# A change to a kernel

A Trainium2 kernel in raw Bass. Each change is traced through the code before it is run; then its result is given, and at the end why.

## The inputs

From the reference program:

~~~python
kernel_name = 'mk_metaformer_d2_conv_nhwc768_r2_d189d4'
~~~

The reference program's inputs, by name, type and shape:

~~~text
x: float32 [1, 32, 32, 384]
L0_conv_qkv_w: float32 [384, 1152]
L0_conv_qkv_b: float32 [1152]
L0_conv_proj_w: float32 [384, 384]
L0_conv_proj_b: float32 [384]
L0_conv_rel_pos_h: float32 [63, 32]
L0_conv_rel_pos_w: float32 [63, 32]
L0_ffn_Wr: float32 [384, 8]
L0_ffn_br: float32 [8]
L0_ffn_Wgu: float32 [8, 384, 768]
L0_ffn_bgu: float32 [8, 768]
L0_ffn_Wd: float32 [8, 384, 384]
L0_ffn_bd: float32 [8, 384]
L1_conv_w_qkv: float32 [640, 384]
L1_conv_w_out: float32 [384, 384]
L1_ffn_Wg_s: float32 [1, 384, 768]
L1_ffn_Wu_s: float32 [1, 384, 768]
L1_ffn_Wd_s: float32 [1, 768, 384]
L1_ffn_Wg_r: float32 [8, 384, 768]
L1_ffn_Wu_r: float32 [8, 384, 768]
L1_ffn_Wd_r: float32 [8, 768, 384]
L1_ffn_W_router: float32 [384, 8]
L1_ffn_expert_bias: float32 [8]
~~~

## The kernel

This version passes the check below. Parts that the changes do not touch are left out, as marked.

~~~python
from contextlib import ExitStack
import concourse.bass as bass
from concourse import mybir
F32 = mybir.dt.float32
F32R = mybir.dt.float32r
I32 = mybir.dt.int32
U32 = mybir.dt.uint32
ACT = mybir.ActivationFunctionType
ALU = mybir.AluOpType
AX = mybir.AxisListType
P = 128
GRID = 32
T = GRID * GRID
NT = T // P
C = 384
KC = C // P
D = 32
G = P // D
QK_SCALE = D ** -0.5
REL_SCALE = D ** 0.5
BANK = 512
HALF = T // BANK
WIN = 7
MASKED = -float(2 ** 100)
E = 8
# ... lines 26 to 31 left out
        self.eng, self.sem, self.n, self.off = eng, sem, 0, None
    def value(self):
        return self.n if self.off is None else self.off + self.n
    def wait(self, ins):
        self.n += 1
        ins.then_inc(self.sem, 1)
        self.eng.wait_ge(self.sem, self.value())
    def enter(self, turn, per_turn):
        self.first, self.per = self.n, per_turn
# ... lines 41 to 47 left out
        self.layer, self.I, self.slots = layer, inner, slots
        self.IC = inner // P
        self.blocks = ROUTED_BLOCKS
        self.blocks_before = layer * ROUTED_BLOCKS
def build(nc, x, qkv_w, qk_b, v_b, proj_w, proj_b, rel_both, Wr0, br0, Wgu0, bgu0, Wd0, bd0,
          w_qkv1, w_out1, Wg_s, Wu_s, Wd_s, Wg_r, Wu_r, Wd_r, Wr1, br1, out):
    ctx = ExitStack()
    base = [nc.sbuf_base + (-nc.sbuf_base) % 64]
# ... lines 56 to 65 left out
    with ctx:
        def sem(name):
            return ctx.enter_context(nc.semaphore(name))
        X = sb("X", [P, NT, C])
        lane = base[0]
        Xn = sb("Xn", [P, NT, C])
        expS = nc.alloc_sbuf_tensor_at("expS", [P, 4, 2 * BANK], F32, offset=lane)
        k_part0 = nc.alloc_sbuf_tensor_at("k_part0", [P, 2, 2, T], F32R, offset=lane)
        base[0] = lane + 4 * 4 * 2 * BANK
        XnT = sb("XnT", [P, KC, T])
        ident = sb("ident", [P, P])
        before = sb("before", [P, P])
        ones = sb("ones", [P, P])
        stats = sb("stats", [P, NT, 6])
        mv = sb("mv", [P, NT, 2])
        var_eps = sb("var_eps", [P, NT])
        std = sb("std", [P, NT])
        rstd = sb("rstd", [P, NT])
        router_w = sb("router_w", [P, 2, KC, E])
        router_b = sb("router_b", [P, 2])
        mask_const = nc.alloc_sbuf_tensor_at("mask_const", [P, T], F32, offset=base[0])
        logits_t = sb("logits_t", [P, T])
# ... lines 88 to 91 left out
        logits = sb("logits", [P, NT, E])
        top8 = sb("top8", [P, NT, 8])
        top8i = sb("top8i", [P, NT, 8], U32)
# ... lines 95 to 122 left out
        nmax = sb("nmax", [P, KC, G * NT])
        nmax_part = sb("nmax_part", [P, 2, G, NT // HALF])
        attT = XnT
        arena = base[0]
        STACK = 4 * G * T
# ... lines 128 to 135 left out
        PARTS = 4 * KC * 6 * T
        QA = [[at("QA00", [P, G, T], PARTS, F32R), at("QA01", [P, G, T], 0, F32R)]]
        KS = [[at("KS00", [P, G, T], PARTS + STACK, F32R), at("KS01", [P, G, T], STACK, F32R)]]
        QB = [[at("QB00", [P, G, T], PARTS + 2 * STACK, F32R), at("QB01", [P, G, T], 2 * STACK, F32R)]]
# ... lines 140 to 143 left out
        Wproj = [at("Wproj0", [P, KC, C], PARTS + 3 * STACK)]
# ... lines 145 to 180 left out
        base[0] = shared_base
# ... lines 182 to 186 left out
        PS = ctx.enter_context(nc.psum_tensor("PS", [P, 8, BANK], F32))
# ... lines 188 to 195 left out
        const_in = sem("const_in")
# ... lines 197 to 202 left out
        wproj_in = sem("wproj_in")
        x_biased = sem("x_biased")
# ... lines 205 to 209 left out
        dve_step = sem("dve_step")
        pool_step = sem("pool_step")
        var_ready = sem("var_ready")
        std_ready = sem("std_ready")
        xn_ready = sem("xn_ready")
        xT_psum = sem("xT_psum")
        xT_act = sem("xT_act")
        xT_dve = sem("xT_dve")
# ... lines 218 to 220 left out
        parts_stored = sem("parts_stored")
        k_stored = sem("k_stored")
        a_in = [sem("a_in0"), sem("a_in1")]
        b_in = [sem("b_in0"), sem("b_in1")]
# ... lines 225 to 228 left out
        max_done = sem("max_done")
# ... lines 230 to 235 stand in the diff
        added_dve = sem("added_dve")
        added_pool = sem("added_pool")
        sums_psum = sem("sums_psum")
        weighted_copied = sem("weighted_copied")
        sums_copied = sem("sums_copied")
        inverted = sem("inverted")
        normalised = sem("normalised")
        proj_psum = sem("proj_psum")
        proj_dve = sem("proj_dve")
        xs_zeroed = sem("xs_zeroed")
        zero_ready = sem("zero_ready")
        logits_psum = sem("logits_psum")
        logits_act = sem("logits_act")
        route_psum = sem("route_psum")
# ... lines 250 to 261 left out
        shared_psum = sem("shared_psum")
# ... lines 263 to 284 left out
        B_DMAS = [[16, 4, 4], [5, 5, 4]]
        W_LOAD = [16 * 4, 16 * 3]
        W_BEFORE = [0, E * W_LOAD[0]]
        PARTS_STORED = KC - 1
        K_DMAS = 2 * G
        def placed(dmas, layer, c):
            return 16 * sum(dmas[la][ch] for la in range(2) for ch in range(KC)
                            if (la, ch) <= (layer, c) and ch % 2 == c % 2)
# ... lines 293 to 304 left out
        EARLY_JOBS = [KC, KC + 1]
# ... lines 306 to 326 left out
        def rel_views(kind, lo, a, bank):
            src = PS[:, bank, 0:4 * KC * GRID].rearrange("p (r c n) -> p c r n", r=4, c=KC)
# ... lines 329 to 331 left out
        U = [len(units(0)), len(units(1))]
        PV_BEFORE = [0, KC * U[0]]
        TILES = G * NT // HALF
        BLOCKS = KC * HALF
        def pieces(hb):
            return TILES * HALF if 0 < hb < BLOCKS else TILES
# ... lines 338 to 344 stand in the diff
            return (0, T) if layer == 0 else (max(qt - 1, 0) * P, min(qt + 2, NT) * P)
        def pieces_at(hb, v):
            n, count = TILE_UNITS[hb // BLOCKS], pieces(hb)
            return range(count * v // n, count * (v + 1) // n) if v < n else range(0)
        def exp_tile(layer, c, u):
            n = (U[0] * c + u) % 3 if layer == 0 else u % 2
            return expS2[:, :, :] if n == 2 else expS[:, 2 * n:2 * n + 2, :]
# ... lines 352 to 363 stand in the diff
            return hb // HALF % KC, j // (NT // HALF), hb % HALF * (NT // HALF) + j % (NT // HALF)
        def piece_place(hb, i):
            if hb % BLOCKS == 0:
# ... lines 367 to 534 left out
        def _(pool):
# ... lines 536 to 583 left out
            for layer in range(2):
                if layer == 0:
                    pool.wait_ge(bias_in, 16 * 2)
                    pool.wait_ge(xn_ready, NT)
                    pool.tensor_tensor(X[:, :, :], X[:, :, :],
                                       p_bias[:, :].rearrange("p (a c) -> p a c", a=1).broadcast_to([P, NT, C]),
                                       ALU.add).then_inc(x_biased, 1)
                    for t in range(NT):
                        pool.wait_ge(v_copied, t + 1)
                        pool.tensor_tensor(V[:, t, :], V[:, t, :], v_bias[:, :], ALU.add).then_inc(v_biased, 1)
                if layer:
                    pool.wait_ge(job_dve, job_number(1, "k", 0))
                    for dst, src in ((KS[1][0][0:D], k_part(1, 0, False)), (KS[1][0][3 * D:P], k_part(1, 0, True))):
                        for g in range(G):
                            pool.dma_start(dst[:, g, :].bitcast(F32), src[D * g:D * g + D].bitcast(F32)).then_inc(k_in[1], 16)
# ... lines 599 to 605 stand in the diff
                        pool.wait_ge(sums_psum, hb - 1)
                    if v > 1:
                        pool.wait_ge(added_pool, adds_through(hb, v) - 1)
                    for pair in range(2):
# ... lines 610 to 612 left out
                        heads = slice(g0 % 2 * BANK, 2 * BANK)
                        acc = exp_acc[:, hb % 2, g0:2 * pair + 2, :].rearrange("p g n -> p (g n)")
                        pool.wait_ge(exp_done, 2 * (PER_HALF * hb + v) + pair + 1)
                        older = exp_tile(0, c, u - 1)[:, pair, heads] if v == 1 else acc
                        last = pool.tensor_tensor(acc, older, exp_tile(0, c, u)[:, pair, heads], ALU.add)
                    last.then_inc(added_pool, 1)
                def normalise(hb, cuts):
                    n = BANK // cuts
                    sums, weighted = norm_buffers(hb)
                    pool.wait_ge(weighted_copied, hb + 1)
                    for i in range(cuts):
                        pool.wait_ge(inverted, normalised_before(hb) + i + 1)
                        at_half = hb % HALF * BANK + i * n
                        pool.tensor_tensor(attT[:, hb // HALF % KC, at_half:at_half + n], weighted[:, i * n:(i + 1) * n],
                                           sums[:, i * n:(i + 1) * n], ALU.mult).then_inc(normalised, 1)
                for hb in range(BLOCKS * layer, BLOCKS * (layer + 1)):
# ... lines 629 to 635 stand in the diff
                pool.wait_ge(sums_psum, BLOCKS * (layer + 1))
                def load_weights(gate_up, down, dst_gu, dst_d, done):
                    for n, src in enumerate(gate_up):
                        width = 2 * m.I // len(gate_up)
                        pool.dma_start(dst_gu[:, :, n * width:(n + 1) * width],
                                       src.rearrange("(k p) n -> p k n", p=P)).then_inc(done, 16)
                    pool.dma_start(dst_d, down.rearrange("(k p) n -> p k n", p=P)).then_inc(done, 16)
                def expert(e, slot):
# ... lines 644 to 646 left out
                    if layer == 0:
                        pool.dma_start(bgu[:, slot, :], bgu0[bass.ds(e, 1)].rearrange("a n -> (a n)").partition_broadcast(P)).then_inc(w_in, 16)
# ... lines 649 to 655 stand in the diff
                    expert(q, q)
                if layer:
                    for f in range(m.IC):
# ... lines 659 to 664 left out
                for k in range(TOP):
                    for t in range(NT):
                        pool.indirect_dma_start(
                            xs[:, :], bass.IndirectOffsetOnAxis(ap=row_i[:, k, t:t + 1], axis=0),
# ... lines 669 to 675 stand in the diff
                    done = pool.value_load(end_i[layer][0:1, bass.ds(q, 1)], min_val=1, max_val=m.blocks)
                    pool.wait_ge(w_in, (q * W_LOAD[layer] + W_BEFORE[layer]))
                    pool.wait_ge(y_dve, done + m.blocks_before)
                    expert(q, q % m.slots)
                for par in range(2):
                    pool.wait_ge(y_stored[par], 16 * (layer + 1) * ((m.blocks + 1 - par) // 2))
                for t in range(NT):
                    if t >= 4 or layer:
                        pool.wait_ge(added, NT * layer + max(t - 3, 0))
                    for k in range(TOP):
                        pool.indirect_dma_start(
                            got[:, t % 4, k, :], None, ys[:, :],
# ... lines 688 to 709 stand in the diff
                if layer == 0:
                    act.wait_ge(qk_bias_in, 16)
                for n, (kind, a, b) in enumerate(jobs(layer)):
                    act.wait_ge(job_psum, JOBS[0] * layer + n + 1)
                    bank = job_bank(layer, n)
                    cols = slice(b * BANK, (b + 1) * BANK)
                    if kind == "q":
# ... lines 717 to 720 left out
                        else:
                            act.activation(q_part(1, a, False)[:, cols], PS[:, bank, :], ACT.Copy).then_inc(hi_act, 1)
                        continue
                    if kind == "k":
# ... lines 725 to 729 left out
                        else:
                            act.activation(k_part(1, a, False)[:, cols], PS[:, bank, :], ACT.Copy).then_inc(hi_act, 1)
                        continue
# ... lines 733 to 745 stand in the diff
                def unit_exp(c, unit, lo, hi, pair):
                    act.wait_ge(score_psum, unit * 2 + (2 * base + c * (2 * U[layer]) + pair + 1))
                    number = c * U[layer] + unit
                    if pair == 0 and layer:
                        act.wait_ge(pv_done, base + number - 1)
# ... lines 751 to 757 stand in the diff
                    act.activation(exp_tile(layer, c, unit)[:, pair, :].rearrange("p (b n) -> p b n", b=2)[:, :, lo:hi],
                                   PS[:, 2 * pair:2 * pair + 2, lo:hi], ACT.Exp, scale=QK_SCALE).then_inc(exp_done, 1)
# ... lines 760 to 763 left out
                def buffers_free(hb):
                    kept = 2 if layer == 0 else 1
                    if hb >= kept:
                        act.wait_ge(normalised, normalised_before(hb - kept + 1))
                def copy_weighted(hb):
                    c, half = hb // HALF % KC, hb % HALF
                    act.wait_ge(pv_done, base + U[layer] * c + U[layer] // 2 * (half + 1))
# ... lines 771 to 782 stand in the diff
                for c in range(KC):
                    for unit, (half, kt, lo, hi) in enumerate(units(layer)):
                        v = unit % per_half
# ... lines 786 to 799 stand in the diff
                def round_weights(chunks):
# ... lines 801 to 805 left out
                for half in range(HALF):
                    cols = slice(half * BANK, (half + 1) * BANK)
                    if layer:
                        if half:
                            act.wait_ge(xT_dve, 2 * (2 * layer + 2))
                        for kc in range(KC):
# ... lines 812 to 818 stand in the diff
                act.wait_ge(gap_ready, layer + 1)
                act.activation(weight[:, 1, :], gap[:, :], ACT.Exp).then_inc(exp_gap, 1)
                if layer:
                    round_weights(range(3, m.IC))
                o = m.blocks_before
                if layer:
                    for n in range(HALF * m.IC):
                        act.wait_ge(shared_psum, n + 1)
# ... lines 827 to 862 left out
                all_blocks(act, step)
# ... lines 864 to 885 stand in the diff
                if t % (NT // 2) == NT // 2 - 1:
                    st.wait(last)
            for layer in range(2):
# ... lines 889 to 896 left out
                for n, (kind, a, b) in enumerate(jobs(layer)):
                    bank = job_bank(layer, n)
                    cols = slice(b * BANK, (b + 1) * BANK)
# ... lines 900 to 911 left out
                def maxima(hb, some):
                    for i in some:
# ... lines 914 to 917 left out
                        if hb == 0:
                            src, dst = PS[:, bank:bank + 2, :], nmax[:, c, NT * g + qt:NT * g + qt + 1]
                        elif layer == 0:
                            src, dst = PS[:, bank, :], nmax_part[:, i % HALF, g, qt % (NT // HALF):qt % (NT // HALF) + 1]
                        else:
                            src, dst = PS[:, bank, 0:hi - lo], nmax[:, c, NT * g + qt:NT * g + qt + 1]
                        dve.tensor_reduce(dst, src, axis=AX.XY if hb == 0 else AX.X,
                                          op=ALU.max, negate=True).then_inc(max_done, 1)
                def merge(hb):
                    c, half = hb // HALF % KC, hb % HALF
                    dst = nmax[:, c, :].rearrange("p (g h n) -> p g h n", g=G, h=HALF)[:, :, half, :]
# ... lines 929 to 975 stand in the diff
                        cols = slice(half * BANK, (half + 1) * BANK)
                        for kc in range(KC):
                            dve.wait_ge(xn_hi_ready, KC * half + kc + 1)
# ... lines 979 to 991 stand in the diff
                for k in range(TOP):
                    last = dve.tensor_tensor(chosen[:, k],
                                             iota_e[:, :].rearrange("p (a e) -> p a e", a=1).broadcast_to([P, NT, E]),
                                             top_f[:, :, k:k + 1].broadcast_to([P, NT, E]), ALU.is_equal)
                st.wait(last)
                dve.tensor_tensor(picked[:, :, :], chosen[:, 0], chosen[:, 1], ALU.add).then_inc(picked_ready, 1)
                dve.wait_ge(exp_gap, layer + 1)
                st.wait(dve.tensor_scalar(weight[:, 0, :], weight[:, 1, :], 1.0, None, ALU.add))
                st.wait(dve.reciprocal(weight[:, 0, :], weight[:, 0, :]))
# ... lines 1001 to 1005 left out
                for r, shift in enumerate((1, 2, 4)):
                    src, dst = tile_cum[r], tile_cum[r + 1]
# ... lines 1008 to 1119 left out
        def _(pe):
            pe.wait_ge(ident_ready, 1)
            def run_jobs(layer, first, end):
                pe.wait_ge(wq_in[layer], 16)
                for n, (kind, a, b) in list(enumerate(jobs(layer)))[first:end]:
                    bank = job_bank(layer, n)
                    if layer == 0 and n >= LATE_JOBS + 2:
                        evacuated(pe, layer, n - 2)
                    elif n >= 8:
                        evacuated(pe, layer, n - 8)
                    if kind in ("q", "k"):
                        if layer == 0 and kind == "k" and (a, b) == (0, 0):
                            pe.wait_ge(wk_in, 16)
                        col = (0 if kind == "q" else C) + a * P
                        for kc in range(KC):
                            last = pe.matmul(PS[:, bank, :], Wqkv[layer][:, kc, col:col + P], XnT[:, kc, b * BANK:(b + 1) * BANK],
                                             start=kc == 0, stop=kc == KC - 1)
                    else:
                        if a == 0 and kind == "relh":
                            evacuated(pe, layer, HALF * KC - 1)
                            pe.wait_ge(rel_ready, 1)
                        for r in range(4):
                            i = 4 * a + r
                            rhs = (q32[:, :, i * GRID:(i + 1) * GRID] if kind == "relh" else
                                   q32[:, :, :].rearrange("p c (h w) -> p c h w", w=GRID)[:, :, :, i])
                            table = rel_diff[:, i] if kind == "relh" else relw_bd[:, i:i + GRID, :]
                            last = pe.matmul(PS[:, bank, r * KC * GRID:(r + 1) * KC * GRID].rearrange("p (c n) -> p c n", c=KC),
                                             table.rearrange("p j g -> p (j g)"), rhs, start=r == 0, stop=r == 3, skip_group_check=True)
# ... lines 1148 to 1173 stand in the diff
                v_col, v_width = (2 * C, C) if layer == 0 else (C + P, P)
                njobs = len(jobs(layer))
# ... lines 1176 to 1186 left out
                def max_piece(hb, i):
# ... lines 1188 to 1192 left out
                    if hb % BLOCKS == 0:
                        if i >= 3:
# ... lines 1195 to 1201 stand in the diff
                        last = pe.matmul(PS[:, bank + (k - lo) // BANK, 0:n], QA[layer][c % 2][:, g, qt * P:(qt + 1) * P],
                                         KS[layer][c % 2][:, g, k:k + n], start=True, stop=True)
                    last.then_inc(max_psum, 1)
                def maxima_rows(hb):
                    if 0 < hb < BLOCKS:
# ... lines 1207 to 1224 stand in the diff
                        g = 2 * pair + j
                        keys = KS[layer][c % 2][:, g, kt * P:(kt + 1) * P]
                        queries = slice(half * BANK + lo, half * BANK + hi)
# ... lines 1228 to 1232 left out
                def probabilities(c, u, g):
                    half, kt, lo, hi = units(layer)[u]
                    return exp_tile(layer, c, u)[:, g // 2, (g % 2) * BANK + lo:(g % 2) * BANK + hi]
                def weighted(c, u):
                    half, kt, lo, hi = units(layer)[u]
                    first, last_one = u % (U[layer] // 2) == 0, (u + 1) % (U[layer] // 2) == 0
                    pe.wait_ge(exp_done, 2 * (PV_BEFORE[layer] + U[layer] * c + u + 1))
                    if first and (layer or c or half):
                        pe.wait_ge(weighted_copied, 2 * (KC * layer + c) + half)
                    for g in range(G):
                        vcol = P * c + D * g if layer == 0 else D * g
                        last = pe.matmul(PS[D * g:D * g + D, 6, lo:hi], V[:, kt, vcol:vcol + D], probabilities(c, u, g),
                                         start=first, stop=last_one, skip_group_check=True)
                    last.then_inc(pv_done, 1)
                def sums(c, u):
                    half, kt, lo, hi = units(layer)[u]
                    first, last_one = u % (U[layer] // 2) == 0, (u + 1) % (U[layer] // 2) == 0
                    if first:
                        pe.wait_ge(sums_copied, 2 * (KC * layer + c) + half)
                    for g in range(G):
                        last = pe.matmul(PS[D * g:D * g + D, 7, lo:hi], ones[:, 0:D], probabilities(c, u, g),
                                         start=first, stop=last_one, skip_group_check=True)
                    if last_one:
# ... lines 1256 to 1273 stand in the diff
                for i in range(TILES):
                    max_piece(first_block, i)
# ... lines 1276 to 1283 left out
                for c in range(KC):
                    for u in range(U[layer]):
                        half, v = u // (U[layer] // 2), u % (U[layer] // 2)
                        coming = first_block + HALF * c + half + 1
                        last_block = coming == first_block + BLOCKS
                        some = [] if last_block else list(pieces_at(coming, v))
                        per = 2 if layer == 0 else 1
                        if some and some[0] == 0 and half == 1:
                            pe.wait_ge(a_in[(c + 1) % 2], placed(A_DMAS, layer, c + 1))
# ... lines 1293 to 1297 left out
                        if v == ROWS_AT[layer] and not last_block:
                            maxima_rows(coming)
                        if after[0] < KC:
# ... lines 1301 to 1306 stand in the diff
                        elif v == 1 and (c or half):
# ... lines 1308 to 1329 stand in the diff
                    pe.matmul(PS[:, 7, 0:NT * E], before[:, :], pk, start=True, stop=True)
                    pe.matmul(PS[:, 7, NT * E:2 * NT * E], ones[:, :], pk, start=True, stop=True).then_inc(rank_psum, 1)
# ... lines 1332 to 1334 left out
                else:
                    for n in range(HALF * m.IC):
                        half, f = n // m.IC, n % m.IC
                        cols = slice(half * BANK, (half + 1) * BANK)
# ... lines 1339 to 1440 left out
~~~

## The check

Each version is built for the chip and then run in the instruction-level simulator with its race detector on. The run must end, and the outputs must be finite and agree with the reference within bounds. A version can fail by a data race, a semaphore race, a deadlock, NaN or inf, wrong values, a read of memory that it has not written, or a refusal by the build. The simulator fills memory that was never written with NaN and refuses most reads of bytes that still belong to an earlier tile.

## Change 1, to the kernel above

~~~diff
--- before.py
+++ after.py
@@ -230,6 +230,7 @@
         max_merged = sem("max_merged")
         nmax_psum = sem("nmax_psum")
         nmax_act = sem("nmax_act")
+        nmax_dve = sem("nmax_dve")
         score_psum = sem("score_psum")
         exp_done = sem("exp_done")
         pv_done = sem("pv_done")
@@ -338,7 +339,6 @@
         def max_before(hb):
             return sum(pieces(n) for n in range(hb))
         TAIL_CUTS = 4
-        SUMS_AT = [2, 0]
         TILE_UNITS = [6, 3]
         ROWS_AT = [6, 3]
         def keys_of(layer, qt):
@@ -352,12 +352,28 @@
         def norm_buffers(hb):
             return (sum_exp2, weighted_exp2) if hb < BLOCKS and hb % 2 else (sum_exp, weighted_exp)
         PER_HALF = U[0] // HALF
+        POOL_ALL = 4
+        DIRECT = 2
         def adds_of(hb):
-            return PER_HALF - 1 if hb < BLOCKS - 1 else PER_HALF - 2
+            return PER_HALF - 1 if hb < BLOCKS - 1 else PER_HALF - 1 - DIRECT
         def adds_through(hb, v):
             return sum(adds_of(n) for n in range(hb)) + min(max(v, 1), adds_of(hb))
-        def dve_heads(hb):
-            return 1 if hb < BLOCKS - 1 else 2
+        def dve_adds_through(hb, v):
+            skipped = lambda n: POOL_ALL if n < BLOCKS - 1 else 0
+            return (sum(adds_of(n) - skipped(n) for n in range(hb))
+                    + max(min(max(v, 1), adds_of(hb)) - skipped(hb), 0))
+        def dve_heads(hb, v):
+            if hb == BLOCKS - 1:
+                return 2
+            return 0 if v <= POOL_ALL else 1
+        PROJ_V = [{5: (0, 1), 6: (2, 3)}, {3: (0, 1), 4: (2, 3)}]
+        RESIDUAL_V = [{6: (0, 1), 7: (2, 3)}, {4: (0, 1)}]
+        RECIP_V = [6, 4]
+        RECIP_V_LAST = [2, 1]
+        NORM_V_LAST = 3
+        PROJ_BANK = [4, 5, 4, 5, 0, 1, 2, 3]
+        def xt_bank(n, half, kc):
+            return ([4, 5, 6], [7, 0, 1])[half][kc] if n % 2 else 3 * half + kc
         def normalised_before(hb):
             return (BLOCKS - 1 + TAIL_CUTS) * (hb // BLOCKS) + hb % BLOCKS
         def tile_of(hb, j):
@@ -599,7 +615,7 @@
                 def accumulate(hb, v):
                     if v == 0 or v > adds_of(hb):
                         return
-                    c, u, first = hb // HALF, hb % HALF * PER_HALF + v, dve_heads(hb)
+                    c, u, first = hb // HALF, hb % HALF * PER_HALF + v, dve_heads(hb, v)
                     if v == 1 and hb == 0:
                         pool.wait_ge(parts_stored, 16 * PARTS_STORED)
                     if v == 1 and hb >= 2:
@@ -629,7 +645,9 @@
                     if layer == 0:
                         for v in range(PER_HALF):
                             accumulate(hb, v)
-                    if hb > BLOCKS * layer:
+                            if hb == BLOCKS - 1 and v == NORM_V_LAST:
+                                normalise(hb - 1, 1)
+                    if hb > BLOCKS * layer and hb != BLOCKS - 1:
                         normalise(hb - 1, 1)
                 normalise(BLOCKS * (layer + 1) - 1, TAIL_CUTS)
                 m = moes[layer]
@@ -649,7 +667,7 @@
                         pool.dma_start(bd[:, slot, :], bd0[bass.ds(e, 1)].rearrange("a n -> (a n)").partition_broadcast(P)).then_inc(w_in, 16)
                 if layer:
                     load_weights([Wg_s, Wu_s], Wd_s, shared_gu[:, :, :], shared_d[:, :, :], shared_in)
-                early = 1 if layer else m.slots
+                early = 1 if layer else m.slots - 1
                 for q in range(early):
                     if q:
                         pool.wait_ge(w_in, W_BEFORE[layer] + q * W_LOAD[layer])
@@ -669,7 +687,8 @@
                             Xn[:, t, :], None).then_inc(scattered, 16)
                 for q in range(early, m.slots):
                     pool.wait_ge(w_in, W_BEFORE[layer] + q * W_LOAD[layer])
-                    pool.wait_ge(shared_psum, HALF * m.IC)
+                    if layer:
+                        pool.wait_ge(shared_psum, HALF * m.IC)
                     expert(q, q)
                 pool.wait_ge(tables_ready, layer + 1)
                 with pool.Fori(m.slots, E) as q:
@@ -688,22 +707,23 @@
                             bass.IndirectOffsetOnAxis(ap=row_i[:, k, t:t + 1], axis=0)).then_inc(got_in[t % 4], 16)
         @block.scalar
         def _(act):
+            def root(n, half):
+                act.wait_ge(var_ready, 2 * n + half + 1)
+                tiles = slice(NT // 2 * half, NT // 2 * (half + 1))
+                act.activation(std[:, tiles], var_eps[:, tiles], ACT.Sqrt).then_inc(std_ready, 1)
             def ln_and_transposes(n):
-                def root(half):
-                    act.wait_ge(var_ready, 2 * n + half + 1)
-                    tiles = slice(NT // 2 * half, NT // 2 * (half + 1))
-                    act.activation(std[:, tiles], var_eps[:, tiles], ACT.Sqrt).then_inc(std_ready, 1)
                 def copy(half, kc):
                     act.wait_ge(xT_psum, 6 * n + 3 * half + kc + 1)
-                    act.activation(XnT[:, kc, half * BANK:(half + 1) * BANK], PS[:, 3 * half + kc, :],
+                    act.activation(XnT[:, kc, half * BANK:(half + 1) * BANK], PS[:, xt_bank(n, half, kc), :],
                                    ACT.Copy).then_inc(xT_act, 1)
-                root(0)
-                if n % 2:
-                    root(1)
+                if n % 2 == 0:
+                    root(n, 0)
+                else:
+                    root(n, 1)
                 for kc in range(KC):
                     copy(0, kc)
                 if n % 2 == 0:
-                    root(1)
+                    root(n, 1)
                 copy(1, 0)
             for layer in range(2):
                 ln_and_transposes(2 * layer)
@@ -733,13 +753,12 @@
                     dst, src = rel_views(kind, False, a, bank)
                     act.activation(dst, src, ACT.Copy).then_inc(hi_act, 1)
                 base = PV_BEFORE[layer]
-                def copy_rows(c, half, pair):
+                def copy_rows(c, half):
                     hb = BLOCKS * layer + HALF * c + half
-                    if pair == 0:
-                        act.wait_ge(nmax_psum, hb + 1)
-                        act.wait_ge(b_in[c % 2], placed(B_DMAS, layer, c))
+                    act.wait_ge(nmax_psum, 2 * hb + 1)
+                    act.wait_ge(b_in[c % 2], placed(B_DMAS, layer, c))
                     rows = 1 if layer == 0 else D
-                    for g in (2 * pair, 2 * pair + 1):
+                    for g in range(2):
                         last = act.activation(QB[layer][c % 2][D:D + rows, g, half * BANK:(half + 1) * BANK],
                                               PS[D * g:D * g + rows, 4, :], ACT.Copy)
                     last.then_inc(nmax_act, 1)
@@ -751,7 +770,7 @@
                     elif pair == 0 and number >= 3:
                         hb, v = divmod(number - 3, PER_HALF)
                         act.wait_ge(pv_done, number - 2)
-                        act.wait_ge(added_dve, adds_through(hb, v))
+                        act.wait_ge(added_dve, dve_adds_through(hb, v))
                         act.wait_ge(added_pool, adds_through(hb, v))
                     elif pair == 0 and number == 2:
                         act.wait_ge(parts_stored, 16 * PARTS_STORED)
@@ -771,12 +790,11 @@
                     buffers_free(hb)
                     act.activation(norm_buffers(hb)[1][:, :], PS[:, 6, :], ACT.Copy).then_inc(weighted_copied, 1)
                 def copy_sums(hb):
-                    act.wait_ge(sums_psum, hb + 1)
+                    act.wait_ge(pv_done, base + U[layer] * (hb // HALF % KC) + U[layer] // 2 * (hb % HALF + 1))
                     buffers_free(hb)
                     act.activation(norm_buffers(hb)[0][:, :], PS[:, 7, :], ACT.Copy).then_inc(sums_copied, 1)
                 act.activation(warm[:, :], ones[:, 0:1], ACT.Exp)
-                copy_rows(0, 0, 0)
-                copy_rows(0, 0, 1)
+                copy_rows(0, 0)
                 if layer == 0:
                     act.wait_ge(k_stored, 16 * 2)
                 per_half = U[layer] // HALF
@@ -786,14 +804,16 @@
                         next_rows = v == per_half - 1 and HALF * c + half + 1 < BLOCKS
                         for pair in range(2):
                             unit_exp(c, unit, lo, hi, pair)
-                            if next_rows:
-                                copy_rows(c + half, 1 - half, pair)
+                            if next_rows and pair == 0:
+                                copy_rows(c + half, 1 - half)
                         hb = BLOCKS * layer + HALF * c + half
                         if v == 0 and (c or half):
                             copy_weighted(hb - 1)
-                        if v == SUMS_AT[layer] and (c or half):
+                        if layer and v == 0 and (c or half):
                             copy_sums(hb - 1)
-                copy_sums(BLOCKS * (layer + 1) - 1)
+                root(2 * layer + 1, 0)
+                if layer:
+                    copy_sums(BLOCKS * (layer + 1) - 1)
                 copy_weighted(BLOCKS * (layer + 1) - 1)
                 m = moes[layer]
                 ln_and_transposes(2 * layer + 1)
@@ -812,7 +832,7 @@
                             act.wait_ge(xT_act, 4 * (2 * layer + 1) + 3 + half)
                             act.activation(xn_hi[:, kc, cols], XnT[:, kc, cols], ACT.Copy).then_inc(xn_hi_ready, 1)
                     act.wait_ge(logits_psum, 2 * layer + half + 1)
-                    act.activation(logits_t[0:E, cols], PS[0:E, 6 + half, :], ACT.Identity,
+                    act.activation(logits_t[0:E, cols], PS[0:E, 2 + half, :], ACT.Identity,
                                    bias=router_b[0:E, layer:layer + 1]).then_inc(logits_act, 1)
                 if layer:
                     round_weights(range(1, 3))
@@ -864,22 +884,28 @@
         @block.vector
         def _(dve):
             st = Steps(dve, dve_step)
-            def normalise(n, half, eps):
+            def variances(n, half, eps):
                 tiles = range(NT // 2 * half, NT // 2 * (half + 1))
                 ts = slice(tiles[0], tiles[-1] + 1)
                 for t in tiles:
                     last = dve.bn_aggr(mv[:, t, :], stats[:, t, :])
                 st.wait(last)
                 dve.tensor_scalar(var_eps[:, ts], mv[:, ts, 1], eps, None, ALU.add).then_inc(var_ready, 1)
+            def scaled(n, half):
+                tiles = range(NT // 2 * half, NT // 2 * (half + 1))
+                ts = slice(tiles[0], tiles[-1] + 1)
                 dve.wait_ge(std_ready, 2 * n + half + 1)
                 st.wait(dve.reciprocal(rstd[:, ts], std[:, ts]))
                 for t in tiles:
                     dve.tensor_scalar(Xn[:, t, :], X[:, t, :], mv[:, t, 0:1], rstd[:, t:t + 1],
                                       ALU.subtract, ALU.mult).then_inc(xn_ready, 1)
+            def normalise(n, half, eps):
+                variances(n, half, eps)
+                scaled(n, half)
             def copy_transposes(n):
                 for kc in (1, 2):
                     dve.wait_ge(xT_psum, 6 * n + 3 + kc + 1)
-                    dve.tensor_copy(XnT[:, kc, BANK:2 * BANK], PS[:, 3 + kc, :]).then_inc(xT_dve, 1)
+                    dve.tensor_copy(XnT[:, kc, BANK:2 * BANK], PS[:, xt_bank(n, 1, kc), :]).then_inc(xT_dve, 1)
             def statistics(t, sem, count):
                 dve.wait_ge(sem, count)
                 last = dve.bn_stats(stats[:, t, :], X[:, t, :])
@@ -929,47 +955,75 @@
                     dve.wait_ge(max_done, max_before(hb + 1))
                     dve.tensor_tensor(dst, nmax_part[:, 0], nmax_part[:, 1], ALU.min).then_inc(max_merged, 1)
                 def reciprocals(hb, cuts):
-                    dve.wait_ge(sums_copied, hb + 1)
                     n, sums = BANK // cuts, norm_buffers(hb)[0]
+                    if layer == 0:
+                        dve.wait_ge(sums_psum, hb + 1)
+                        if hb >= 2:
+                            dve.wait_ge(normalised, normalised_before(hb - 1))
+                    else:
+                        dve.wait_ge(sums_copied, hb - BLOCKS + 1)
                     for i in range(cuts):
-                        dve.reciprocal(sums[:, i * n:(i + 1) * n], sums[:, i * n:(i + 1) * n]).then_inc(inverted, 1)
+                        src = PS[:, 7, i * n:(i + 1) * n] if layer == 0 else sums[:, i * n:(i + 1) * n]
+                        dve.reciprocal(sums[:, i * n:(i + 1) * n], src).then_inc(inverted, 1)
                 def accumulate(hb, v):
-                    if v == 0 or v > adds_of(hb):
+                    heads = dve_heads(hb, v)
+                    if v == 0 or v > adds_of(hb) or heads == 0:
                         return
                     c, u = hb // HALF, hb % HALF * PER_HALF + v
-                    heads = dve_heads(hb)
                     acc = exp_acc[:, hb % 2, 0:heads, :].rearrange("p g n -> p (g n)")
                     dve.wait_ge(exp_done, 2 * (PER_HALF * hb + v) + 1)
-                    if v == 1 and hb == 0:
-                        dve.wait_ge(parts_stored, 16 * PARTS_STORED)
-                    if v == 1 and hb >= 2:
+                    if v == 1:
                         dve.wait_ge(sums_psum, hb - 1)
-                    if v > 1:
-                        dve.wait_ge(added_dve, adds_through(hb, v) - 1)
+                    elif dve_heads(hb, v - 1) == 0:
+                        dve.wait_ge(added_pool, adds_through(hb, v - 1))
+                    else:
+                        dve.wait_ge(added_dve, dve_adds_through(hb, v) - 1)
                     older = exp_tile(0, c, u - 1)[:, 0, 0:heads * BANK] if v == 1 else acc
                     dve.tensor_tensor(acc, older, exp_tile(0, c, u)[:, 0, 0:heads * BANK], ALU.add).then_inc(added_dve, 1)
+                def copy_rows(hb):
+                    c = hb // HALF % KC
+                    dve.wait_ge(nmax_psum, 2 * hb + 2)
+                    dve.wait_ge(b_in[c % 2], placed(B_DMAS, layer, c))
+                    rows = 1 if layer == 0 else D
+                    for g in range(2, G):
+                        last = dve.tensor_copy(QB[layer][c % 2][D:D + rows, g, hb % HALF * BANK:(hb % HALF + 1) * BANK],
+                                               PS[D * g:D * g + rows, 4, :])
+                    last.then_inc(nmax_dve, 1)
+                def residual(t):
+                    dve.wait_ge(proj_psum, NT * layer + t + 1)
+                    if layer == 0:
+                        dve.wait_ge(x_biased, 1)
+                    dve.tensor_tensor(X[:, t, :], X[:, t, :], PS[:, PROJ_BANK[t], 0:C], ALU.add).then_inc(proj_dve, 1)
+                    statistics(t, proj_dve, NT * layer + t + 1)
                 first_block, end_block = BLOCKS * layer, BLOCKS * (layer + 1)
                 maxima(first_block, range(TILES))
+                copy_rows(first_block)
                 for hb in range(first_block, end_block):
+                    last = hb == end_block - 1
                     for v in range(U[layer] // HALF):
                         if layer == 0:
                             accumulate(hb, v)
-                        if hb + 1 < end_block:
+                        if not last:
                             maxima(hb + 1, pieces_at(hb + 1, v))
                             if layer == 0 and v == TILE_UNITS[0] - 1:
                                 merge(hb + 1)
-                        if v == ROWS_AT[layer] and hb > first_block:
+                            if v == ROWS_AT[layer]:
+                                copy_rows(hb + 1)
+                        if v == (RECIP_V_LAST if last else RECIP_V)[layer] and hb > first_block:
                             reciprocals(hb - 1, 1)
+                        if last:
+                            for t in RESIDUAL_V[layer].get(v, ()):
+                                residual(t)
+                if layer:
+                    for t in (2, 3):
+                        residual(t)
+                variances(2 * layer + 1, 0, 1e-5)
                 reciprocals(end_block - 1, TAIL_CUTS)
+                scaled(2 * layer + 1, 0)
+                for t in range(NT // HALF, NT):
+                    residual(t)
+                normalise(2 * layer + 1, 1, 1e-5)
                 m = moes[layer]
-                for t in range(NT):
-                    dve.wait_ge(proj_psum, NT * layer + t + 1)
-                    if layer == 0:
-                        dve.wait_ge(x_biased, 1)
-                    dve.tensor_tensor(X[:, t, :], X[:, t, :], PS[:, t, 0:C], ALU.add).then_inc(proj_dve, 1)
-                    statistics(t, proj_dve, NT * layer + t + 1)
-                    if t % (NT // 2) == NT // 2 - 1:
-                        normalise(2 * layer + 1, t // (NT // 2), 1e-5)
                 copy_transposes(2 * layer + 1)
                 if layer:
                     for half in range(HALF):
@@ -979,13 +1033,15 @@
                             dve.tensor_tensor(xn_lo[kc][:, cols], XnT[:, kc, cols], xn_hi[:, kc, cols].bitcast(F32),
                                               ALU.subtract).then_inc(xn_lo_ready, 1)
                 dve.wait_ge(pool_const, 1)
-                dve.wait_ge(route_psum, layer + 1)
-                st.wait(dve.tensor_copy(logits[:, :, :], PS[:, 6, 0:NT * E].rearrange("p (t e) -> p t e", e=E)))
-                for t in range(NT):
-                    last = dve.max(top8[:, t, :], logits[:, t, :])
-                st.wait(last)
-                for t in range(NT):
-                    last = dve.max_index(top8i[:, t, :], top8[:, t, :], logits[:, t, :])
+                for half in range(HALF):
+                    ts = slice(NT // HALF * half, NT // HALF * (half + 1))
+                    dve.wait_ge(route_psum, HALF * layer + half + 1)
+                    st.wait(dve.tensor_copy(logits[:, ts, :], PS[:, 6, ts.start * E:ts.stop * E].rearrange("p (t e) -> p t e", e=E)))
+                    for t in range(ts.start, ts.stop):
+                        last = dve.max(top8[:, t, :], logits[:, t, :])
+                    st.wait(last)
+                    for t in range(ts.start, ts.stop):
+                        last = dve.max_index(top8i[:, t, :], top8[:, t, :], logits[:, t, :])
                 st.wait(last)
                 dve.tensor_tensor(gap[:, :], top8[:, :, 1], top8[:, :, 0], ALU.subtract).then_inc(gap_ready, 1)
                 st.wait(dve.tensor_copy(top_f[:, :, :], top8i[:, :, 0:2]))
@@ -1148,26 +1204,36 @@
                     last.then_inc(job_psum, 1)
             def transposes(n):
                 layer = n // 2
-                for half in range(HALF):
-                    if n % 2:
-                        pe.wait_ge(proj_dve, NT * layer + 3 * (half + 1))
+                def transpose(half):
                     for kc in range(KC):
                         for t in range(4 * half, 4 * half + 4):
                             pe.wait_ge(xn_ready, NT * n + t + 1)
-                            last = pe.transpose(PS[:, 3 * half + kc, (t % 4) * P:(t % 4 + 1) * P], Xn[:, t, kc * P:(kc + 1) * P], ident[:, :])
+                            last = pe.transpose(PS[:, xt_bank(n, half, kc), (t % 4) * P:(t % 4 + 1) * P], Xn[:, t, kc * P:(kc + 1) * P], ident[:, :])
                         last.then_inc(xT_psum, 1)
+                def copied(half):
                     pe.wait_ge(xT_act, 4 * n + 3 + half)
                     if half:
                         pe.wait_ge(xT_dve, 2 * (n + 1))
-                    if n % 2:
-                        pe.wait_ge(const_in, 16 * 4)
-                        pe.wait_ge(proj_dve, NT * layer + 7 + half)
-                        for kc in range(KC):
-                            last = pe.matmul(PS[0:E, 6 + half, :], router_w[:, layer, kc, :], XnT[:, kc, half * BANK:(half + 1) * BANK],
-                                             start=kc == 0, stop=kc == KC - 1)
-                        last.then_inc(logits_psum, 1)
-                    elif half == 0:
-                        run_jobs(layer, 0, EARLY_JOBS[layer])
+                if n % 2 == 0:
+                    transpose(0)
+                    copied(0)
+                    run_jobs(layer, 0, EARLY_JOBS[layer])
+                    transpose(1)
+                    copied(1)
+                    return
+                pe.wait_ge(normalised, normalised_before(BLOCKS * layer) + BLOCKS - 1 + TAIL_CUTS)
+                transpose(0)
+                pe.wait_ge(inverted, normalised_before(BLOCKS * layer) + BLOCKS - 1 + TAIL_CUTS)
+                pe.wait_ge(proj_dve, NT * layer + 6)
+                transpose(1)
+                for half in range(HALF):
+                    copied(half)
+                    pe.wait_ge(const_in, 16 * 4)
+                    pe.wait_ge(proj_dve, NT * layer + 7 + half)
+                    for kc in range(KC):
+                        last = pe.matmul(PS[0:E, 2 + half, :], router_w[:, layer, kc, :], XnT[:, kc, half * BANK:(half + 1) * BANK],
+                                         start=kc == 0, stop=kc == KC - 1)
+                    last.then_inc(logits_psum, 1)
             for layer in range(2):
                 transposes(2 * layer)
                 run_jobs(layer, EARLY_JOBS[layer], JOBS[layer])
@@ -1195,7 +1261,8 @@
                             pe.wait_ge(max_done, number - 2)
                     else:
                         if i == 0:
-                            pe.wait_ge(nmax_act, 2 * hb)
+                            pe.wait_ge(nmax_act, hb)
+                            pe.wait_ge(nmax_dve, hb)
                         pe.wait_ge(max_done, number if i == 0 else number - 1)
                     for k in range(lo, hi, BANK):
                         n = min(k + BANK, hi) - k
@@ -1207,18 +1274,19 @@
                         pe.wait_ge(max_merged, hb)
                     else:
                         pe.wait_ge(max_done, max_before(hb + 1))
-                    for n in range(NT // HALF):
-                        for g in range(G):
-                            c, column = hb // HALF % KC, NT * g + hb % HALF * (NT // HALF) + n
-                            last = pe.matmul(PS[D * g:D * g + D, 4, n * P:(n + 1) * P],
-                                             nmax[:, c, column:column + 1].broadcast_to([P, D]), ident[:, :],
-                                             start=n == 0, stop=n == NT // HALF - 1, skip_group_check=True)
-                    last.then_inc(nmax_psum, 1)
+                    for pair in range(2):
+                        for n in range(NT // HALF):
+                            for g in (2 * pair, 2 * pair + 1):
+                                c, column = hb // HALF % KC, NT * g + hb % HALF * (NT // HALF) + n
+                                last = pe.matmul(PS[D * g:D * g + D, 4, n * P:(n + 1) * P],
+                                                 nmax[:, c, column:column + 1].broadcast_to([P, D]), ident[:, :],
+                                                 start=n == 0, stop=n == NT // HALF - 1, skip_group_check=True)
+                        last.then_inc(nmax_psum, 1)
                 def scores(c, u, pair):
                     half, kt, lo, hi = units(layer)[u]
                     use = 2 * (PV_BEFORE[layer] + U[layer] * c + u) + pair
                     if u % (U[layer] // 2) == 0:
-                        pe.wait_ge(nmax_act, 2 * (BLOCKS * layer + HALF * c + half) + pair + 1)
+                        pe.wait_ge(nmax_dve if pair else nmax_act, BLOCKS * layer + HALF * c + half + 1)
                     if use >= 2:
                         pe.wait_ge(exp_done, use - 1)
                     for j in range(2):
@@ -1256,18 +1324,33 @@
                         last.then_inc(sums_psum, 1)
                 def totals(hb):
                     end = hb == BLOCKS - 1
-                    pe.wait_ge(added_dve, adds_through(hb, PER_HALF))
+                    pe.wait_ge(added_dve, dve_adds_through(hb, PER_HALF))
                     pe.wait_ge(added_pool, adds_through(hb, PER_HALF))
                     if hb:
-                        pe.wait_ge(sums_copied, hb)
+                        pe.wait_ge(inverted, hb)
                     for g in range(G):
                         last = pe.matmul(PS[D * g:D * g + D, 7, :], ones[:, 0:D], exp_acc[:, hb % 2, g, :],
                                          start=True, stop=not end, skip_group_check=True)
+                    if not end:
+                        last.then_inc(sums_psum, 1)
+                def direct_sums(u, end):
+                    pe.wait_ge(exp_done, 2 * (PV_BEFORE[0] + U[0] * (KC - 1) + u + 1))
+                    for g in range(G):
+                        last = pe.matmul(PS[D * g:D * g + D, 7, :], ones[:, 0:D], probabilities(KC - 1, u, g),
+                                         start=False, stop=end, skip_group_check=True)
                     if end:
-                        for g in range(G):
-                            last = pe.matmul(PS[D * g:D * g + D, 7, :], ones[:, 0:D], probabilities(KC - 1, U[0] - 1, g),
-                                             start=False, stop=True, skip_group_check=True)
-                    last.then_inc(sums_psum, 1)
+                        last.then_inc(sums_psum, 1)
+                def project(t):
+                    pe.wait_ge(normalised, normalised_before(BLOCKS * layer)
+                               + (BLOCKS - 1 if t < NT // HALF else BLOCKS + t - NT // HALF))
+                    if t == 0:
+                        pe.wait_ge(wproj_in, 16 * (layer + 1))
+                    if t in (2, 3):
+                        pe.wait_ge(proj_dve, NT * layer + t - 1)
+                    for kc in range(KC):
+                        last = pe.matmul(PS[:, PROJ_BANK[t], 0:C], attT[:, kc, t * P:(t + 1) * P], Wproj[layer][:, kc, :],
+                                         start=kc == 0, stop=kc == KC - 1)
+                    last.then_inc(proj_psum, 1)
                 pe.wait_ge(a_in[0], placed(A_DMAS, layer, 0))
                 pe.wait_ge(k_in[layer], 16 * K_DMAS)
                 first_block = BLOCKS * layer
@@ -1301,6 +1384,11 @@
                             scores(*after, 1)
                         for i in some[per:2 * per]:
                             max_piece(coming, i)
+                        direct = layer == 0 and last_block and v >= PER_HALF - DIRECT
+                        if direct:
+                            if v == PER_HALF - DIRECT:
+                                totals(BLOCKS - 1)
+                            direct_sums(u, v == PER_HALF - 1)
                         weighted(c, u)
                         if layer:
                             sums(c, u)
@@ -1308,22 +1396,20 @@
                             totals(HALF * c + half - 1)
                         for i in some[2 * per:]:
                             max_piece(coming, i)
-                if layer == 0:
-                    totals(BLOCKS - 1)
-                for t in range(NT):
-                    pe.wait_ge(normalised, (BLOCKS - 1 + TAIL_CUTS) * layer + (BLOCKS - 1 if t < NT // HALF else BLOCKS + t - NT // HALF))
-                    if t == 0:
-                        pe.wait_ge(wproj_in, 16 * (layer + 1))
-                    for kc in range(KC):
-                        last = pe.matmul(PS[:, t, 0:C], attT[:, kc, t * P:(t + 1) * P], Wproj[layer][:, kc, :],
-                                         start=kc == 0, stop=kc == KC - 1)
-                    last.then_inc(proj_psum, 1)
+                        if last_block:
+                            for t in PROJ_V[layer].get(v, ()):
+                                project(t)
+                for t in range(NT // HALF, NT):
+                    project(t)
                 m = moes[layer]
                 transposes(2 * layer + 1)
-                pe.wait_ge(logits_act, 2 * (layer + 1))
-                for t in range(NT):
-                    last = pe.transpose(PS[:, 6, t * E:(t + 1) * E], logits_t[0:E, t * P:(t + 1) * P], ident[0:E, 0:E])
-                last.then_inc(route_psum, 1)
+                for half in range(HALF):
+                    pe.wait_ge(logits_act, 2 * layer + half + 1)
+                    if half:
+                        pe.wait_ge(xT_act, 4 * (2 * layer + 1) + 4)
+                    for t in range(NT // HALF * half, NT // HALF * (half + 1)):
+                        last = pe.transpose(PS[:, 6, t * E:(t + 1) * E], logits_t[0:E, t * P:(t + 1) * P], ident[0:E, 0:E])
+                    last.then_inc(route_psum, 1)
                 def ranks():
                     pe.wait_ge(picked_ready, layer + 1)
                     pk = picked[:, :, :].rearrange("p t e -> p (t e)")
~~~

### Trace

1. Hunks in order.
- `nmax_dve` semaphore is added and `SUMS_AT` is removed.
- `POOL_ALL`, `DIRECT`, `dve_adds_through`, `dve_heads(hb, v)`, the projection/residual/reciprocal schedules, `PROJ_BANK` and `xt_bank` are added.
- Pool: `accumulate` takes more heads; `normalise(4)` moves inside the last layer-0 block; one weight slot less is loaded early.
- ScalarE: `root` is lifted out; `copy_rows` covers only g 0 and 1 (PS bank 4); `copy_sums` (bank 7, `sums_copied`) runs only in layer 1; logits are read from banks 2 and 3.
- VectorE: `normalise` is split; `reciprocals` reads bank 7 directly in layer 0; `copy_rows` for g 2 and 3; `residual`; routing in halves from bank 6.
- TensorE: transposes use `xt_bank`, `maxima_rows` works in pairs, plus `direct_sums`, `project` and two-step routing.

2. Constants: `HALF = 1024 // 512 = 2`, `KC = 3`, so `BLOCKS = 6`; layer 0 has hb 0..5, layer 1 has hb 6..11. `U[0]` is given by `exp_done`'s use with `PER_HALF = U[0] // HALF`; the keys per half are 8 tiles, so `PER_HALF` is consistent with 8.

3. Does the new division of adds stay ordered? For hb < 5, v = 1..4: `dve_heads` is 0, so Pool adds all four heads. At v = 5 VectorE takes head 0 and executes `dve.wait_ge(added_pool, adds_through(hb, v - 1))`, so Pool's add at v = 4 is complete. At v = 6 it waits on `added_dve` one below its own number. For hb = 0, `dve_adds_through(0, 5)` is 1 and `(0, 7)` is 3, matching three VectorE adds. In hb 5, `adds_of` is 7 - 2 = 5, two heads each. ScalarE's overwrite of an exp slot waits for both counts. The accumulation closes.

4. Row copies: PE writes pair 0 into partitions 0..63 of bank 4 and increments `nmax_psum` to 2hb+1, then writes pair 1 into 64..127. ScalarE may read quadrants 0 and 1 while PE writes quadrants 2 and 3. The Trainium skill's PSUM page states that different quadrants of one bank may be accessed together. The next hb's first scores wait `nmax_act` and `nmax_dve` at hb+1, so bank 4 is read before the following rows on PE's in-order stream.

5. Layer-0 bank 7: `totals(hb)` waits `inverted >= hb`, so the previous sums have been read by `dve.reciprocal`. VectorE writes `norm_buffers(hb)[0]` after `normalised_before(hb - 1)`, so block hb-2 has been consumed; the two buffers alternate. For the last block, `totals(5)` opens with `stop=False` at v = 6, `direct_sums` adds units 6 and 7, and only the end one increments `sums_psum`. Six increments result.

6. Could the end of layer 0 cycle? PE projects t = 0 at v = 5 after `normalised >= 5`. That needs Pool's `normalise(4)` at v = 3, `copy_weighted(4)` by ScalarE at v = 0, and `reciprocals(4)` at v = 2, which needs `totals(4)` at PE's v = 1. Each is earlier on its queue. `project(2)` waits `proj_dve >= 1`, supplied by VectorE at v = 6 after adds that end at v = 5. ScalarE's `root(1, 0)` waits `var_ready >= 3`, supplied after residuals 0..3. These do not depend on `copy_weighted(5)`. No cycle shows.

7. Transposes for n = 1: half 0 uses banks 4, 5, 6 after all of `normalised` and `xn_ready`; half 1 uses 7, 0, 1 after all `inverted` and `proj_dve >= 6`. Residuals 4 and 5 release banks 0 and 1; logits in 2 and 3 wait for `proj_dve` 7 and 8. These close.

8. Routing halves: PE writes bank 6 columns 0..31 and increments `route_psum`, then, after `logits_act` reaches 2, writes columns 32..63. VectorE reads columns 0..31 after the first increment. Does anything hold PE's second write behind that read? The waits are `logits_act` and `xT_act`, both from ScalarE, neither following VectorE's read. The bytes differ, but bank and quadrants are the same, which the skill's PSUM page treats as a collision if simultaneous. The instants depend on ScalarE's second logits activation, so overlap is possible, not certain; it occurs in layer 0.

9. Now `sums_copied` in every place. Increments: ScalarE's `copy_sums`, called under `if layer and v == 0 and (c or half)` and `if layer: copy_sums(...)`. Layer 0 therefore contributes 0, where it used to contribute 6. Layer 1 contributes at most 6. Waiters: VectorE uses `dve.wait_ge(sums_copied, hb - BLOCKS + 1)`, renumbered to 1..6. `totals` now waits on `inverted`. The remaining waiter is PE's `sums(c, u)`: `if first: pe.wait_ge(sums_copied, 2 * (KC * layer + c) + half)`. It lies between the hunks and is unaltered.

10. Trip by trip: `sums` is called only under `if layer:`. At layer 1, c = 0, u = 0: half = 0 and `first` is true, so the target is 2 * (3 + 0) + 0 = 6. The value then is 0. Could a copy come first? `copy_sums(6)` waits for `pv_done >= base + U[1] // 2`, which needs every `weighted` of the first half. PE is in order and stops in `sums(0, 0)` after only `weighted(0, 0)`. So `pv_done` stays at `base + 1`. `U[1] // 2` is more than one unit, since `PROJ_V[1]` and `RESIDUAL_V[1]` use v up to 4. ScalarE cannot reach the increment. Even a one-unit half could supply at most one, not six.

11. Weighing: step 10 is a stop on every schedule. Step 8 is earlier in the program but depends on simultaneous access to disjoint bytes of a bank, so it ranks as possible. The other examined handoffs close. The forecast is that layer 0 completes and the run hangs in the first attention unit of layer 1, PE waiting for `sums_copied` to reach 6.

Verdict before the run: it deadlocks (chance of passing: 3 in 100).

### Result

The version failed with a data race.

~~~text
PsumBankConflict: PSUM bank conflict (core 0): PE WRITE(PS) and the earlier DVE READ(PS) both use PSUM bank 6, partitions 0-31, and nothing orders them: the earlier instruction is DVE instruction #319 and engine PE is only synchronized with DVE instructions through #318.
Prior Instruction I-3028 : DVE TensorCopy wait:S[route_psum]>=1 out=[dt.float32@logits_70_set:[[64, 128], [1, 32]]] in=[dt.float32@PS_set+3072:[[4096, 128], [1, 32]]]  update:S[dve_step]++1
Current Instruction I-6078 :  PE Matmult wait:S[xT_act]>=8 out=[dt.float32@PS_set+3104:[[4096, 128], [1, 8]]] in=[dt.float32@ident_54_set:[[128, 8], [1, 8]], dt.float32@logits_t_65_set+512:[[1024, 8], [1, 128]]] start_tensor_calc=True stop_tensor_calc=True is_transpose=True tile_size=(32, 128) tile_position=(0, 0) 
~~~

## Trying a fix

Step 8 names this: I-6078 writes bank 6 beside DVE #319's read, while PE knows only #318. PE needs the first copy's completion. Also mended: step 10's stale `sums_copied` target, and `copy_sums` waiting on `pv_done`, which `weighted` raises before `sums` finishes bank 7.

~~~diff
--- before.py
+++ after.py
@@ -248,4 +248,5 @@
         logits_psum = sem("logits_psum")
         logits_act = sem("logits_act")
+        logits_copied = sem("logits_copied")
         route_psum = sem("route_psum")
         gap_ready = sem("gap_ready")
@@ -791,5 +792,5 @@
                     act.activation(norm_buffers(hb)[1][:, :], PS[:, 6, :], ACT.Copy).then_inc(weighted_copied, 1)
                 def copy_sums(hb):
-                    act.wait_ge(pv_done, base + U[layer] * (hb // HALF % KC) + U[layer] // 2 * (hb % HALF + 1))
+                    act.wait_ge(sums_psum, hb + 1)
                     buffers_free(hb)
                     act.activation(norm_buffers(hb)[0][:, :], PS[:, 7, :], ACT.Copy).then_inc(sums_copied, 1)
@@ -1037,5 +1038,6 @@
                     ts = slice(NT // HALF * half, NT // HALF * (half + 1))
                     dve.wait_ge(route_psum, HALF * layer + half + 1)
-                    st.wait(dve.tensor_copy(logits[:, ts, :], PS[:, 6, ts.start * E:ts.stop * E].rearrange("p (t e) -> p t e", e=E)))
+                    dve.tensor_copy(logits[:, ts, :], PS[:, 6, ts.start * E:ts.stop * E].rearrange("p (t e) -> p t e", e=E)).then_inc(logits_copied, 1)
+                    dve.wait_ge(logits_copied, HALF * layer + half + 1)
                     for t in range(ts.start, ts.stop):
                         last = dve.max(top8[:, t, :], logits[:, t, :])
@@ -1316,6 +1318,6 @@
                     half, kt, lo, hi = units(layer)[u]
                     first, last_one = u % (U[layer] // 2) == 0, (u + 1) % (U[layer] // 2) == 0
-                    if first:
-                        pe.wait_ge(sums_copied, 2 * (KC * layer + c) + half)
+                    if first and (c or half):
+                        pe.wait_ge(sums_copied, 2 * c + half)
                     for g in range(G):
                         last = pe.matmul(PS[D * g:D * g + D, 7, lo:hi], ones[:, 0:D], probabilities(c, u, g),
@@ -1408,4 +1410,5 @@
                     if half:
                         pe.wait_ge(xT_act, 4 * (2 * layer + 1) + 4)
+                        pe.wait_ge(logits_copied, HALF * layer + 1)
                     for t in range(NT // HALF * half, NT // HALF * (half + 1)):
                         last = pe.transpose(PS[:, 6, t * E:(t + 1) * E], logits_t[0:E, t * P:(t + 1) * P], ident[0:E, 0:E])
~~~

The second routing group now follows VectorE's first read, and that read needs nothing PE does later. In layer 1 `sums` waits for 1 to 5 copies, and each copy follows its `sums_psum`, which counts 7 to 12. The new counts are 1 to 4 on `logits_copied`. The main risk is a further layer 1 or expert-phase fault in left-out lines, since the first run stopped in layer 0. Chance of passing: 77 in 100.

The patched version passed the check.

The pass confirms the whole patched version, which was not run on a chip; no hunk was tested alone. The patch cures the race: the `logits_copied` wait orders TensorE's second routing group behind VectorE's first copy in both layers. It gives up the overlap of that copy with the second group's transposes. Sending the second group to bank 7 should keep it, as the wait on `xT_act` already covers ScalarE's read there.

## Why change 1 failed

The rule is one of order per bank and quadrant: accesses there by two different engines must be ordered, whatever the columns. Here TensorE's write must be ordered after VectorE's earlier read. It comes from the PSUM page of the Trainium skill. Before the change all eight transposes preceded one increment and one read, so no write of the routing group could follow that read.

A run on the chip would go wrong if the accesses overlap: the Trainium skill's PSUM page says two engines in one bank and quadrant at once raise an error even on disjoint columns, and colliding reads mostly return wrong data.

The trace in hindsight. Step 8 found the exact pair, but called the overlap "possible, not certain", and on that ground step 11 ranked it below the hang. It was assumed that the checker needs simultaneity. It needs only a missing order, and step 8 had already found none. The printed order also decided: layer 0 routing comes before layer 1's `sums`, so the race is met first.

The hang in steps 9 and 10 is sound by the code but was not run. The patched version lacks it: `if first and (c or half):` with `2 * c + half`.

No step tested the changed wait in `copy_sums`. `weighted(c, u)` increments `pv_done` before `sums(c, u)` writes bank 7, so for the five copies made inside the blocks no printed line ordered ScalarE's read after the last sums of its half. The sixth copy comes after `root`, which waits for residuals whose projections follow those sums. This too was not run alone; the patched version restores `act.wait_ge(sums_psum, hb + 1)`.

To carry over. When a PSUM result is split so that a reader starts after the first part, check that the next write to the same bank and quadrants waits for that reader, even if the columns differ. A missing order fails this race check, so rank it by where it stands in the program rather than by how likely an overlap is.
